# Cross-attention context path: one context buffer instead of two, the key mask moved wholly into the score bias, and an earlier slot for the first value product

A Trainium2 kernel in raw Bass, reviewed for correctness before it was run.

## The reference

~~~python
import numpy as np
import jax
import jax.numpy as jnp
def _softmax(x, axis=-1):
    return jax.nn.softmax(x, axis=axis)
def _gelu(x):
    return jax.nn.gelu(x, approximate=True)
def _silu(x):
    return jax.nn.silu(x)
def _sigmoid(x):
    return jax.nn.sigmoid(x)
def _layernorm(x, axis=-1, eps=1e-05):
    m = jnp.mean(x, axis=axis, keepdims=True)
    v = jnp.var(x, axis=axis, keepdims=True)
    return (x - m) / jnp.sqrt(v + eps)
def _scatter_add(tgt, idx, src, axis=0):
    return tgt.at[idx].add(src)
def _segment_sum(src, seg, n):
    return jax.ops.segment_sum(src, seg, n)
kernel_name = 'mk_decoder_preln_d1_seqx_r8_6795c0'
def setup_inputs(seed: int=0):
    np.random.seed(seed)
    _w = jnp.asarray
    def _rec_inputs():
        import jax
        import jax.numpy as jnp
        _rk = jax.random.key(seed)
        x = 7.22e-05 + 1 * jax.random.normal(jax.random.fold_in(_rk, 1), (128, 64, 128), jnp.float32)
        _lenS = 64 - jax.random.randint(jax.random.fold_in(_rk, 7), (128,), 0, max(1, 64 // 4) + 1, jnp.int32)
        _lenS2 = 64 - jax.random.randint(jax.random.fold_in(_rk, 8), (128,), 0, max(1, 64 // 4) + 1, jnp.int32)
        _ctx_1024P = jax.random.normal(jax.random.fold_in(_rk, 11), (128, 16, 128), jnp.float32)
        _ctx_1024c = jax.random.dirichlet(jax.random.fold_in(_rk, 511), 0.3 * jnp.ones((16,), jnp.float32), (128, 64))
        _ctx_1024t = jnp.einsum('bsk,bkd->bsd', _ctx_1024c, _ctx_1024P)
        _ctx_1024t = _ctx_1024t * jax.lax.rsqrt(jnp.mean(jnp.square(_ctx_1024t)) + 1e-12) * 0.953939
        ctx_1024 = 4.13588e-05 + 0.999923 * (_ctx_1024t + 0.3 * jax.random.normal(jax.random.fold_in(_rk, 611), (128, 64, 128), jnp.float32))
        _validS = jnp.arange(64)[None, :] < _lenS[:, None]
        _validS2 = jnp.arange(64)[None, :] < _lenS2[:, None]
        _causal = jnp.tril(jnp.ones((64, 64), dtype=bool))
        mask_BxS2_if1 = jnp.where(jnp.ones((128, 64), dtype=bool), 1, 0).astype(jnp.int32)
        return (x, ctx_1024, mask_BxS2_if1)
    x, ctx_1024, mask_BxS2_if1 = _rec_inputs()
    def _L0_attn_setup():
        import jax, jax.numpy as jnp
        import numpy as np
        D_MODEL = 128
        N_HEADS = 16
        DH = D_MODEL // N_HEADS
        B, T = (4, 256)
        ROPE_BASE = 10000.0
        EPS = 1e-06
        def _rope(q, k, base=ROPE_BASE):
            half = q.shape[-1] // 2
            freqs = jnp.arange(half, dtype=q.dtype)
            inv_freq = base ** (-freqs / half)
            pos = jnp.arange(q.shape[2], dtype=q.dtype)
            ang = pos[:, None] * inv_freq[None, :]
            c = jnp.cos(ang)[None, None]
            s = jnp.sin(ang)[None, None]
            def rot(x):
                x1 = x[..., :half]
                x2 = x[..., half:2 * half]
                return jnp.concatenate([x1 * c - x2 * s, x1 * s + x2 * c], axis=-1)
            return (rot(q), rot(k))
        def _phi(x):
            return jax.nn.elu(x) + 1.0
        def _forward(x, Wq, Wk, Wv, Wo):
            Bx, Tx, D = x.shape
            H, dh = (N_HEADS, D // N_HEADS)
            q = (x @ Wq.T).reshape(Bx, Tx, H, dh).transpose(0, 2, 1, 3)
            k = (x @ Wk.T).reshape(Bx, Tx, H, dh).transpose(0, 2, 1, 3)
            v = (x @ Wv.T).reshape(Bx, Tx, H, dh).transpose(0, 2, 1, 3)
            q, k = _rope(q, k)
            q = _phi(q)
            k = _phi(k)
            qT = q.transpose(2, 0, 1, 3)
            kT = k.transpose(2, 0, 1, 3)
            vT = v.transpose(2, 0, 1, 3)
            def step(carry, qkv):
                K_sum, KV = carry
                q_t, k_t, v_t = qkv
                K_sum = K_sum + k_t
                KV = KV + k_t[..., :, None] * v_t[..., None, :]
                num = jnp.einsum('bhd,bhde->bhe', q_t, KV)
                den = jnp.maximum(jnp.einsum('bhd,bhd->bh', q_t, K_sum), EPS)
                return ((K_sum, KV), num / den[..., None])
            init = (jnp.zeros((Bx, H, dh), x.dtype), jnp.zeros((Bx, H, dh, dh), x.dtype))
            _, Y = jax.lax.scan(step, init, (qT, kT, vT))
            Y = Y.transpose(1, 0, 2, 3).reshape(Bx, Tx, D)
            return Y @ Wo.T
        key = jax.random.key(seed)
        kx, kq, kk, kv, ko = jax.random.split(key, 5)
        scale = 0.02
        return {'x': jax.random.normal(kx, (B, T, D_MODEL), jnp.float32), 'Wq': jax.random.normal(kq, (D_MODEL, D_MODEL), jnp.float32) * scale, 'Wk': jax.random.normal(kk, (D_MODEL, D_MODEL), jnp.float32) * scale, 'Wv': jax.random.normal(kv, (D_MODEL, D_MODEL), jnp.float32) * scale, 'Wo': jax.random.normal(ko, (D_MODEL, D_MODEL), jnp.float32) * scale}
    _L0_attn_all = _L0_attn_setup()
    _L0_attn_in = {k: v for k, v in _L0_attn_all.items() if k in ('Wq', 'Wk', 'Wv', 'Wo')}
    del _L0_attn_all
    def _L0_xattn_setup():
        import jax, jax.numpy as jnp
        import numpy as np
        import math
        EMBED_DIM = 128
        NUM_HEADS = 16
        D_K = EMBED_DIM // NUM_HEADS
        def _separate_heads(x):
            B, S, _ = x.shape
            return x.reshape(B, S, NUM_HEADS, D_K).transpose(0, 2, 1, 3)
        key = jax.random.key(seed)
        kq, kk, kv = jax.random.split(key, 3)
        B, S, E = (4, 256, EMBED_DIM)
        q = jax.random.normal(kq, (B, S, E), dtype=jnp.float32)
        k = jax.random.normal(kk, (B, S, E), dtype=jnp.float32)
        v = jax.random.normal(kv, (B, S, E), dtype=jnp.float32)
        mask = jnp.ones((B, S), dtype=jnp.int32)
        return {'q': q, 'k': k, 'v': v, 'mask': mask}
    _L0_xattn_all = _L0_xattn_setup()
    _L0_xattn_in = {k: v for k, v in _L0_xattn_all.items() if k in ()}
    del _L0_xattn_all
    def _L0_ffn_setup():
        import jax, jax.numpy as jnp
        import numpy as np
        EPS = 1e-05
        LN_EPS = 1e-05
        NUM_EXPERTS = 8
        TOP_K = 2
        HIDDEN = 128
        INTER = 256
        def _swiglu(x, wg, wu, wd):
            return jax.nn.silu(x @ wg) * (x @ wu) @ wd
        key = jax.random.key(seed)
        ks = jax.random.split(key, 10)
        B, S, H, I, E = (8, 512, HIDDEN, INTER, NUM_EXPERTS)
        std_h = 1.0 / np.sqrt(H)
        std_i = 1.0 / np.sqrt(I)
        return {'x': jax.random.normal(ks[0], (B, S, H), dtype=jnp.float32), 'ln_scale': jnp.ones((H,), dtype=jnp.float32), 'ln_bias': jnp.zeros((H,), dtype=jnp.float32), 'gate_w': jax.random.normal(ks[1], (E, H), dtype=jnp.float32) * 0.01, 'Wg': jax.random.normal(ks[2], (E, H, I), dtype=jnp.float32) * std_h, 'Wu': jax.random.normal(ks[3], (E, H, I), dtype=jnp.float32) * std_h, 'Wd': jax.random.normal(ks[4], (E, I, H), dtype=jnp.float32) * std_i, 'sWg': jax.random.normal(ks[5], (H, I), dtype=jnp.float32) * std_h, 'sWu': jax.random.normal(ks[6], (H, I), dtype=jnp.float32) * std_h, 'sWd': jax.random.normal(ks[7], (I, H), dtype=jnp.float32) * std_i}
    _L0_ffn_all = _L0_ffn_setup()
    _L0_ffn_in = {k: v for k, v in _L0_ffn_all.items() if k in ('ln_scale', 'ln_bias', 'gate_w', 'Wg', 'Wu', 'Wd', 'sWg', 'sWu', 'sWd')}
    del _L0_ffn_all
    return {'x': x, 'ctx_1024': ctx_1024, 'mask_BxS2_if1': mask_BxS2_if1, 'L0_attn_Wq': _L0_attn_in['Wq'], 'L0_attn_Wk': _L0_attn_in['Wk'], 'L0_attn_Wv': _L0_attn_in['Wv'], 'L0_attn_Wo': _L0_attn_in['Wo'], 'L0_ffn_ln_scale': _L0_ffn_in['ln_scale'], 'L0_ffn_ln_bias': _L0_ffn_in['ln_bias'], 'L0_ffn_gate_w': _L0_ffn_in['gate_w'], 'L0_ffn_Wg': _L0_ffn_in['Wg'], 'L0_ffn_Wu': _L0_ffn_in['Wu'], 'L0_ffn_Wd': _L0_ffn_in['Wd'], 'L0_ffn_sWg': _L0_ffn_in['sWg'], 'L0_ffn_sWu': _L0_ffn_in['sWu'], 'L0_ffn_sWd': _L0_ffn_in['sWd']}
def reference(x, ctx_1024, mask_BxS2_if1, L0_attn_Wq, L0_attn_Wk, L0_attn_Wv, L0_attn_Wo, L0_ffn_ln_scale, L0_ffn_ln_bias, L0_ffn_gate_w, L0_ffn_Wg, L0_ffn_Wu, L0_ffn_Wd, L0_ffn_sWg, L0_ffn_sWu, L0_ffn_sWd):
    import jax
    import jax.numpy as jnp
    def _L0_attn_ref(x, Wq, Wk, Wv, Wo):
        import jax, jax.numpy as jnp
        import numpy as np
        D_MODEL = 128
        N_HEADS = 16
        DH = D_MODEL // N_HEADS
        B, T = (4, 256)
        ROPE_BASE = 10000.0
        EPS = 1e-06
        def _rope(q, k, base=ROPE_BASE):
            half = q.shape[-1] // 2
            freqs = jnp.arange(half, dtype=q.dtype)
            inv_freq = base ** (-freqs / half)
            pos = jnp.arange(q.shape[2], dtype=q.dtype)
            ang = pos[:, None] * inv_freq[None, :]
            c = jnp.cos(ang)[None, None]
            s = jnp.sin(ang)[None, None]
            def rot(x):
                x1 = x[..., :half]
                x2 = x[..., half:2 * half]
                return jnp.concatenate([x1 * c - x2 * s, x1 * s + x2 * c], axis=-1)
            return (rot(q), rot(k))
        def _phi(x):
            return jax.nn.elu(x) + 1.0
        def _forward(x, Wq, Wk, Wv, Wo):
            Bx, Tx, D = x.shape
            H, dh = (N_HEADS, D // N_HEADS)
            q = (x @ Wq.T).reshape(Bx, Tx, H, dh).transpose(0, 2, 1, 3)
            k = (x @ Wk.T).reshape(Bx, Tx, H, dh).transpose(0, 2, 1, 3)
            v = (x @ Wv.T).reshape(Bx, Tx, H, dh).transpose(0, 2, 1, 3)
            q, k = _rope(q, k)
            q = _phi(q)
            k = _phi(k)
            qT = q.transpose(2, 0, 1, 3)
            kT = k.transpose(2, 0, 1, 3)
            vT = v.transpose(2, 0, 1, 3)
            def step(carry, qkv):
                K_sum, KV = carry
                q_t, k_t, v_t = qkv
                K_sum = K_sum + k_t
                KV = KV + k_t[..., :, None] * v_t[..., None, :]
                num = jnp.einsum('bhd,bhde->bhe', q_t, KV)
                den = jnp.maximum(jnp.einsum('bhd,bhd->bh', q_t, K_sum), EPS)
                return ((K_sum, KV), num / den[..., None])
            init = (jnp.zeros((Bx, H, dh), x.dtype), jnp.zeros((Bx, H, dh, dh), x.dtype))
            _, Y = jax.lax.scan(step, init, (qT, kT, vT))
            Y = Y.transpose(1, 0, 2, 3).reshape(Bx, Tx, D)
            return Y @ Wo.T
        return _forward(x, Wq, Wk, Wv, Wo)
    def _L0_xattn_ref(q, k, v, mask):
        import jax, jax.numpy as jnp
        import numpy as np
        import math
        EMBED_DIM = 128
        NUM_HEADS = 16
        D_K = EMBED_DIM // NUM_HEADS
        def _separate_heads(x):
            B, S, _ = x.shape
            return x.reshape(B, S, NUM_HEADS, D_K).transpose(0, 2, 1, 3)
        B, S, E = q.shape
        Q = _separate_heads(q)
        K = _separate_heads(k)
        V = _separate_heads(v)
        scale = 1.0 / math.sqrt(D_K)
        scores = jnp.einsum('bhqd,bhkd->bhqk', Q, K) * scale
        scores = jnp.where(mask[:, None, None, :] == 0, jnp.float32(-1000000000.0), scores)
        attn = jax.nn.softmax(scores, axis=-1)
        context = jnp.einsum('bhqk,bhkd->bhqd', attn, V)
        context = context.transpose(0, 2, 1, 3).reshape(B, S, E)
        return context
    def _L0_ffn_ref(x, ln_scale, ln_bias, gate_w, Wg, Wu, Wd, sWg, sWu, sWd):
        import jax, jax.numpy as jnp
        import numpy as np
        EPS = 1e-05
        LN_EPS = 1e-05
        NUM_EXPERTS = 8
        TOP_K = 2
        HIDDEN = 128
        INTER = 256
        def _swiglu(x, wg, wu, wd):
            return jax.nn.silu(x @ wg) * (x @ wu) @ wd
        B, S, H = x.shape
        xf = x.reshape(-1, H)
        mu = jnp.mean(xf, axis=-1, keepdims=True)
        var = jnp.var(xf, axis=-1, keepdims=True)
        xn = (xf - mu) * jax.lax.rsqrt(var + LN_EPS) * ln_scale + ln_bias
        logits = xn @ gate_w.T
        probs = jax.nn.softmax(logits, axis=-1)
        tk_probs, tk_idx = jax.lax.top_k(probs, TOP_K)
        tk_probs = tk_probs / (jnp.sum(tk_probs, axis=-1, keepdims=True) + EPS)
        onehot = tk_idx[..., None] == jnp.arange(NUM_EXPERTS)[None, None, :]
        w = jnp.sum(tk_probs[..., None] * onehot.astype(tk_probs.dtype), axis=1)
        out = _swiglu(xf, sWg, sWu, sWd)
        for e in range(NUM_EXPERTS):
            out = out + w[:, e:e + 1] * _swiglu(xf, Wg[e], Wu[e], Wd[e])
        return out.reshape(B, S, H)
    x = x + _L0_attn_ref(_layernorm(x, axis=-1), L0_attn_Wq, L0_attn_Wk, L0_attn_Wv, L0_attn_Wo)
    x = x + _L0_xattn_ref(_layernorm(x, axis=-1), ctx_1024, ctx_1024, mask_BxS2_if1)
    x = x + _L0_ffn_ref(_layernorm(x, axis=-1), L0_ffn_ln_scale, L0_ffn_ln_bias, L0_ffn_gate_w, L0_ffn_Wg, L0_ffn_Wu, L0_ffn_Wd, L0_ffn_sWg, L0_ffn_sWu, L0_ffn_sWd)
    return x
_drawn_inputs = setup_inputs
def setup_inputs(seed=0):
    import zlib
    import numpy as np
    out = dict(_drawn_inputs(seed))
    spreads = {'L0_ffn_ln_scale': (1.0, 0.2), 'L0_ffn_ln_bias': (0.0, 0.1)}
    factors = {'L0_attn_Wq': 32.277, 'L0_attn_Wk': 27.642}
    for name, (base, spread) in spreads.items():
        noise = np.random.default_rng([zlib.crc32(name.encode()), seed]).standard_normal(out[name].shape)
        drawn = base * np.exp(spread * noise) if base else spread * noise
        out[name] = jnp.asarray(drawn.astype(out[name].dtype))
    for name, factor in factors.items():
        out[name] = (out[name] * factor).astype(out[name].dtype)
    return out
~~~

## The kernel before

This version passed the check below.

Parts that the change does not touch are left out, as marked.

~~~python
import numpy as np
import concourse.bass as bass
from concourse import mybir
from contextlib import ExitStack
F32 = mybir.dt.float32
BF16 = mybir.dt.bfloat16
F32R = mybir.dt.float32r
I32 = mybir.dt.int32
ALU = mybir.AluOpType
ACT = mybir.ActivationFunctionType
AX = mybir.AxisListType.X
P = 128
SEQS, T, D = 128, 64, 128
TOKENS = SEQS * T
H, DH = 16, 8
HALF = DH // 2
TILES = TOKENS // P
GT = 4
GROUPS = TILES // GT
GS = GT * P // T
GN = GT * P
R, C = 8, 2
NP = GS // 2
RH = R // 2
PN = 2 * R * T
TQ = T // 2
QUARTERS = [(s, q) for s in range(2) for q in (0, TQ)]
E9 = DH + 1
SHARED_FROM = GROUPS + 2
BEHIND = 4
RING = 4
E, INTER, TOP = 8, 256, 2
CH = INTER // P
LN_EPS, DEN_EPS, TOP_EPS = 1e-5, 1e-6, 1e-5
SCALE = DH ** -0.5
MASKED = -1e9 / SCALE
NEVER = -3e38
TAKEN = 3e38
UNROLL = 15
PARTS = (8, 4, 2, 2)
NPART = len(PARTS)
PART_END = [sum(PARTS[:n + 1]) for n in range(NPART)]
EARLY = PART_END[-2]
SEGS = NPART * E
PART_TILES = [(TOP * GN * n + E * (P - 1)) // P for n in PART_END]
TILE_MAX = PART_TILES[-1]
REGION = TOKENS + P
SPARE = TILE_MAX - TOP * TOKENS // P
SPARE_AT = E * REGION
ROWS = SPARE_AT + SPARE * P
SUM_EVERY = 3
HALVES = -(-TILE_MAX // P)
PAIRED = 14
BT = 2 * GT
# ... lines 55 to 60 left out
BATCHES = batch_number(GROUPS - 1) + 1
# ... lines 62 to 65 left out
    return first_sent(s - 1)
def early_steps():
    steps = []
    for n, ready in enumerate(PART_TILES[:-1]):
        for _ in range(PARTS[n]):
            steps.append(max(ready + UNROLL - 1, steps[-1] + SUM_EVERY if steps else 0))
    return steps
SUM_AT = early_steps()
LOAD_STEPS = max(TILE_MAX, SUM_AT[-1] + 1)
ROW = D + 2
NOWHERE = 1 << 20
LAG = 6
PAD_BEHIND = 12
E_RING = 6
TILE_BITS = 7
C_STEPS = 18
X_FIRST = 4 * GT
ROW_SLOTS = 4
B_LOADS = 4
SET_ZERO, SET_DVE = 9, 7
Y_RING = 4
SB_ALIGN = 32
CONST = {"ident": P, "late": T, "cos": HALF, "turn": C * HALF, "row": RH, "half": C, "order": E, "before": P,
         "region": E, "place": GT * TOP, "upto": E * E, "share": C, "tile": HALVES, "tile_at": HALVES, "expert_step": SEGS}
CONST_AT = dict(zip(CONST, np.cumsum([0, *CONST.values()])[:-1].tolist()))
CONST_N = sum(CONST.values())
def shape_constants():
    c = np.zeros((P, CONST_N), np.float32)
    def part(name):
        return c[:, CONST_AT[name]:CONST_AT[name] + CONST[name]]
    p = np.arange(P)
    part("ident")[:] = np.eye(P)
    part("late")[:] = np.where((p % T)[:, None] < np.arange(T)[None, :], NEVER, 0.0)
    inv = np.float32(10000.0) ** (-np.arange(HALF, dtype=np.float32) / np.float32(HALF))
    ang = (p % T).astype(np.float32)[:, None] * inv[None, :].astype(np.float32)
    part("cos")[:] = np.cos(ang)
    part("turn")[:] = np.concatenate([-np.sin(ang), np.sin(ang)], axis=1)
    part("row")[:] = (p // DH % RH)[:, None] == np.arange(RH)[None, :]
    part("half")[:] = (p // T)[:, None] == np.arange(C)[None, :]
    part("order")[:] = np.arange(E, 0, -1)[None, :]
    part("before")[:] = p[:, None] < p[None, :]
    part("region")[:] = np.arange(E)[None, :] * REGION
    n = np.arange(GT * TOP)
    part("place")[:] = p[:, None] * GT * TOP + n[None, :]
    part("share")[:] = np.where((p % C)[:, None] == np.arange(C)[None, :], MASKED, 0.0)
    part("upto")[:] = np.tril(np.ones((E, E))).reshape(1, -1)
    numbers = p[:, None] + P * np.arange(HALVES)[None, :]
# ... lines 113 to 120 left out
def decoder_block(nc, x, ctx, mask, wq, wk, wv, wo, ln_scale, ln_bias, gate_w, wg, wu, wd, swg, swu, swd,
                  consts, out):
    routed = nc.dram_tensor("routed", [ROWS, ROW], F32, kind="Internal").ap()
    mixed = nc.dram_tensor("mixed", [TOP * TOKENS, D], F32, kind="Internal").ap()
    with ExitStack() as stack:
        def sb(name, shape, dt=F32):
            room_of[name] = -(-nc.sbuf_base // SB_ALIGN) * SB_ALIGN
            return stack.enter_context(nc.sbuf_tensor(name, shape, dt))
# ... lines 129 to 131 left out
        pair_x = stack.enter_context(nc.psum_tensor("pair_x", [P, PN], F32))
        pair_y = stack.enter_context(nc.psum_tensor("pair_y", [P, PN], F32))
        banks = [pair[:, n * 512:(n + 1) * 512] for pair in (pair_x, pair_y) for n in range(2)]\
            + [stack.enter_context(nc.psum_tensor(f"bank{n}", [P, 512], F32)) for n in range(4, 8)]
        A_O, B_O, FRONT0, FRONT1 = 4, 5, 6, 7
        S_UP, S_O = ((0, 1), (2, 3)), (4, 5)
        F_UP, F_HT, F_X, F_O = (0, 1), (3, 4), (2, 6), (5, 7)
        X = sb("X", [P, TILES, D])
# ... lines 140 to 158 left out
        ident, late, cos, turn, row, halves, order = (
            const(n) for n in ("ident", "late", "cos", "turn", "row", "half", "order"))
        a_stat = sb("a_stat", [P, GT, 6])
        ac_mv = sb("ac_mv", [P, 2 * GT, 2])
# ... lines 163 to 167 left out
        a_xn = sb("a_xn", [P, GT, D])
        a_xnT = sb("a_xnT", [P, GN])
        qk = sb("qk", [P, GT * 2 * D])
        rot = sb("rot", [P, GT * 2 * D])
        phi = sb("phi", [P, GT * 2 * D])
        qT = sb("qT", [P, 2, GN])
        KQ = sb("KQ", [P, E * 2 * INTER])
        Kt, Qt = (KQ[:, n * 2 * GN:(n + 1) * 2 * GN].rearrange("p (m n) -> p m n", m=2) for n in range(2))
        Vblk = sb("Vblk", [P, 2, GS, R, C, E9])
        Qblk = sb("Qblk", [P, RING, 2, RH, T])
        Am = sb("Am", [P, 2, 2, 2, RH, T])
        a_rec = sb("a_rec", [P, 2, R * C])
        a_y = sb("a_y", [P, GT, D])
        a_yT = sb("a_yT", [P, GN])
        b_stat = sb("b_stat", [P, GT, 6])
        b_mv = sb("b_mv", [P, GT, 2])
        bc_rs = sb("bc_rs", [P, 2 * GT])
        b_rs, c_rs2 = (bc_rs[:, n * GT:(n + 1) * GT] for n in range(2))
        b_nm = sb("b_nm", [P, GT])
        b_xn = sb("b_xn", [P, GT, D])
        ctxP = sb("ctxP", [P, GT, D])
        ctxD = sb("ctxD", [P, GS, D])
        maskB = sb("maskB", [P, GN], I32)
        ctxT = sb("ctxT", [P, 2, GN])
        mask_rows = sb("mask_rows", [P, SEQS // T, T], I32)
        bias = sb("bias", [P, SEQS // T, C, T], BF16)
        Kblk = sb("Kblk", [P, RING, 2, RH, T])
        Cblk = sb("Cblk", [P, 2, GS, 2, C, RH // 2, 2, E9])
        mx = sb("mx", [P, 2, 2 * R])
        Ex = sb("Ex", [P, 2, 2, 2, RH, T])
        ExT = sb("ExT", [P, 2, 2, R // 2, C, T])
        b_rec = sb("b_rec", [P, 2, R * C])
        c_stat = sb("c_stat", [P, GT, 6])
        c_row = sb("c_row", [P, ROW_SLOTS, GT, TOP, ROW])
        c_p = sb("c_p", [P, BT, E])
        c_q = sb("c_q", [P, BT, E])
        c_t = sb("c_t", [P, BT, E])
        c_min = sb("c_min", [P, TOP, BT])
        c_pick = sb("c_pick", [P, TOP, BT, E])
        c_sel = sb("c_sel", [P, BT, E], BF16)
        c_m = sb("c_m", [P, BT])
        c_best = sb("c_best", [P, TOP + 1, BT])
        c_hit = sb("c_hit", [P, TOP + 1, BT, E])
        c_e = c_hit[:, TOP]
        c_idx = sb("c_idx", [P, ROW_SLOTS, GT, TOP], I32)
        c_place = sb("c_place", [P, GT, TOP])
        c_base = sb("c_base", [P, SEGS])
# ... lines 215 to 242 left out
        WUP_N = E * 2 * INTER
# ... lines 244 to 248 left out
        s_x_hi = in_room_of("qk", "s_x_hi", [P, 2, GN], F32R)
        s_x_lo = in_room_of("rot", "s_x_lo", [P, 2, GN], F32R)
        shared_up_hi = in_room_of("a_xn", "shared_up_hi", [P, 2, INTER], F32R)
        shared_up_lo = in_room_of("a_xnT", "shared_up_lo", [P, 2, INTER], F32R)
# ... lines 253 to 255 left out
        y_rooms = (Cblk[:].rearrange("p m b i c r q e -> p (m b i c r q e)"), Kblk[:].rearrange("p m s r n -> p (m s r n)"))
        y_in = [y_rooms[u // 2][:, u % 2 * TOP * GN:(u % 2 + 1) * TOP * GN] for u in range(Y_RING)]
        names = """w_in g_in x_in0 x_in1 x_in2 con_in s_in m_in ffw_in set_z set_ps set_cp set_gT set_g set_ps2 set_d
            a_st a_ag ac_pw ac_rsd a_xnd a_xnT_ps a_xnTd a_qk_ps a_qkd a_v_ps a_vd a_r2 a_r1 a_mn a_ex a_ph
            a_qT_ps a_kT_ps a_qb a_s a_am a_av a_rc a_yd a_yT_ps a_yTd a_o a_x1
            b_st b_ag b_mn bc_pw b_rsd b_xnd b_qT_ps b_qcd b_in b_cT_ps b_cTd b_bi b_kb b_cb b_s b_mx b_sb
            b_e b_eT_ps b_eTd b_av b_rc b_qt b_yd
            c_st c_ag c_xf c_cp c_var c_xfT_ps c_xfTd c_lg_ps c_lgd c_ch c_ex c_seld
            c_ps c_posd c_read c_idxd c_put c_next c_tick c_sc0 c_sc1 c_sc2 c_sc3
            t_ch t_all t_T t_done t_spare t_padded
            s_xh s_xl s_up s_si s_hd s_dn s_ac
            f_xT_ps f_xTd f_xTl w_hi w_lo f_up f_si f_hd f_hT_ps f_hTd f_dn f_yd
            y_ad y_sum y_st""".split()
        S = {n: stack.enter_context(nc.semaphore(n)) for n in names}
        c_sc = [S["c_sc0"], S["c_sc1"], S["c_sc2"], S["c_sc3"]]
        f_in = [stack.enter_context(nc.semaphore(f"f_in{u}")) for u in range(UNROLL)]
        f_out = [stack.enter_context(nc.semaphore(f"f_out{u}")) for u in range(UNROLL)]
        y_ld = [stack.enter_context(nc.semaphore(f"y_ld{u}")) for u in range(Y_RING)]
        block = stack.enter_context(nc.Block())
        tok = x.rearrange("(t s) k d -> (s k) t d", s=2)
        tok_out = out.rearrange("(t s) k d -> (s k) t d", s=2)
        ctx_v = ctx.rearrange("b k d -> k b d")
        ctx_p = ctx.rearrange("(t s) k d -> (s k) t d", s=2)
        mixed_v = mixed.rearrange("(g p n) d -> g p (n d)", p=P, n=GT * TOP)
        def group(i):
            return bass.ds(i * GT, GT)
        def steps(step):
            for s in range(-3, GROUPS + BEHIND + 1):
                step(s, s % 2)
        def pair_before(g, j):
            return (g, j - 1) if j else (g - 1, NP - 1)
        def s_before(s, n):
            return isinstance(s, int) and s < n
        def s_is_last(s):
            return isinstance(s, int) and s == GROUPS + BEHIND - 1
        def shared_of(s, k):
            return (s - SHARED_FROM) * GS + k - 2 if isinstance(s, int) else -GS
        def routed_slots(slot):
            for n in range(TILE_MAX + LAG):
                slot(*divmod(n, UNROLL))
        def tile_of(t, u, back):
            n = t * UNROLL + u - back
            return divmod(n, UNROLL) if 0 <= n < TILE_MAX else None
        def turns_of(u, tiles):
            return len(range(u, tiles, UNROLL))
        @block.sync
        def _(sp):
            sp.dma_start(X[:, 0:GT, :], tok[:, 0:GT, :]).then_inc(S["x_in0"], 16)
            sp.dma_start(con[:, :], consts).then_inc(S["con_in"], 16)
            for n, w in enumerate((wq, wk, wv, wo)):
                sp.dma_start(a_xn[:, n, :], w).then_inc(S["w_in"], 16)
            sp.dma_start(b_xn[0:E, 0, :], gate_w).then_inc(S["g_in"], 16)
            sp.dma_start(lnp[:, 0:1], ln_scale.rearrange("(d a) -> d a", a=1)).then_inc(S["g_in"], 16)
            sp.dma_start(lnp[:, 1:2], ln_bias.rearrange("(d a) -> d a", a=1)).then_inc(S["g_in"], 16)
            sp.dma_start(X[:, GT:X_FIRST, :], tok[:, GT:X_FIRST, :]).then_inc(S["x_in1"], 16)
            def load_ctx(j):
                sp.dma_start(ctxP[:, :, :], ctx_p[:, group(j), :]).then_inc(S["b_in"], 16)
                for half in range(2):
                    sp.dma_start(ctxD[half * T:(half + 1) * T, :, :],
                                 ctx_v[:, bass.ds(j * GS, GS), :]).then_inc(S["b_in"], 16)
                sp.dma_start(maskB[:, :], mask[bass.ds(j * GS, GS), :].rearrange("b k -> (b k)")
                             .rearrange("(o n) -> o n", o=1).to_broadcast([P, GN])).then_inc(S["b_in"], 16)
            for half in range(2):
                sp.dma_start(mask_rows[half * T:(half + 1) * T, :, :], mask.rearrange("(n p) k -> p n k", p=T))\
                    .then_inc(S["m_in"], 16)
            load_ctx(0)
            sp.dma_start(X[:, X_FIRST:TILES, :], tok[:, X_FIRST:TILES, :]).then_inc(S["x_in2"], 16)
            for n, w in enumerate((swg, swu)):
                sp.dma_start(shared_up_w[:, n, :], w).then_inc(S["s_in"], 16)
            sp.dma_start(shared_down_w[:, :, :], swd.rearrange("(c i) d -> i c d", c=CH)).then_inc(S["s_in"], 16)
            sp.wait_ge(S["set_z"], 2)
            sp.wait_ge(S["set_d"], SET_DVE)
            sp.dma_start(routed[SPARE_AT:ROWS, :].rearrange("(n p) f -> p n f", p=P),
                         pad[:, :].rearrange("p (o f) -> p o f", o=1).to_broadcast([P, SPARE, ROW]))\
                .then_inc(S["t_spare"], 16)
            with sp.Fori(1, GROUPS) as j:
                sp.wait_ge(S["con_in"], 16)
                sp.wait_ge(S["b_cT_ps"], j)
                sp.wait_ge(S["b_cb"], 4 * j)
                sp.wait_ge(S["b_cTd"], j)
                load_ctx(j)
            sp.wait_ge(S["a_s"], NP * GROUPS)
# ... lines 338 to 343 left out
            def pad_lists():
                for e in range(E):
                    at = sp.value_load(t_pad[0:1, e:e + 1], min_val=e * REGION, max_val=(e + 1) * REGION - P)
                    sp.dma_start(routed[bass.ds(at, P), :], pad[:, :]).then_inc(S["t_padded"], 16)
            def load_tile(n):
                t, u = divmod(n, UNROLL)
                at = sp.value_load(tile_entry(0, n), min_val=0, max_val=ROWS - P)
                if t:
                    sp.wait_ge(f_out[u], 16 * t)
                sp.dma_start(f_x[:, u, :], routed[bass.ds(at, P), :]).then_inc(f_in[u], 16)
            def load_mixed(i):
                u = i % Y_RING
# ... lines 356 to 358 left out
            def store(i):
                sp.wait_ge(S["y_sum"], i + 1)
                sp.dma_start(tok_out[:, group(i), :], X[:, group(i), :]).then_inc(S["y_st"], 16)
            sp.wait_ge(S["t_ch"], 1)
            sp.wait_ge(S["s_dn"], PAD_BEHIND)
# ... lines 364 to 390 left out
        def _(pe):
# ... lines 392 to 397 left out
            def gate_T():
                pe.wait_ge(S["g_in"], 3 * 16)
                pe.transpose(banks[1][:, 0:E], b_xn[0:E, 0, :], ident[0:E, 0:E]).then_inc(S["set_gT"], 1)
            def gate_bias():
                pe.wait_ge(S["set_z"], 1)
# ... lines 403 to 415 left out
            def a_project(f, h):
                if on(h):
                    pe.wait_ge(S["b_cTd"], h + 1)
                elif f >= 1:
                    pe.wait_ge(S["a_ph"], 2 * f)
# ... lines 421 to 444 left out
            def a_q_T(f, h, c):
# ... lines 446 to 451 left out
                else:
                    pe.wait_ge(S["a_vd"], C * f + C)
                turned_T(FRONT1, 0).then_inc(S["a_qT_ps"], 1)
            def a_k_T(f, h, d):
                pe.wait_ge(S["a_r1"], f + 1)
# ... lines 457 to 484 left out
            def b_mask_of(b, j):
                n, row = divmod(GS * b + 2 * j, T)
                for i in range(2):
                    half = slice(i * T, (i + 1) * T)
                    pe.matmul(banks[2 + i][:, :].rearrange("p (s r n) -> p s r n", s=2, r=RH),
                              couple[half, row // 2:row // 2 + 1].to_broadcast([T, P]),
                              bias[half, n, :, :].rearrange("p s (r n) -> p s r n", r=1).to_broadcast([T, 2, RH, T]),
                              start=True, stop=False)
            def quarter_scores(first_bank, stationary, moving, j, s, q, half, par):
                rows = slice(q * DH * RH, (q + 1) * DH * RH)
                return pe.matmul(banks[first_bank + q // C][half * T:(half + 1) * T, s * RH * T:(s + 1) * RH * T],
# ... lines 496 to 532 left out
            def a_out_T(h, f, d):
# ... lines 534 to 538 left out
                for t in range(GT):
                    ins = pe.transpose(banks[FRONT0][:, t * P:(t + 1) * P], a_y[:, t, :], ident)
                ins.then_inc(S["a_yT_ps"], 1)
            def a_out(h, f):
                if on(f):
                    pe.wait_ge(S["a_vd"], C * f + C)
                else:
                    pe.wait_ge(S["b_cTd"], h + 1)
                pe.wait_ge(S["a_yTd"], h + 1)
                for t in range(GT):
                    ins = pe.matmul(banks[FRONT1][:, t * D:(t + 1) * D], a_yT[:, t * P:(t + 1) * P], woT[:, :],
                                    start=True, stop=True)
                ins.then_inc(S["a_o"], 1)
            def b_ctx_T(h, a):
                pe.wait_ge(S["b_in"], B_LOADS * 16 * (h + 1))
                if not isinstance(h, int) or h >= 1:
                    pe.wait_ge(S["b_qcd"], h)
                else:
                    pe.wait_ge(S["a_ph"], 2 * a + 1)
                for b in range(GS // 2):
                    ins = pe.transpose(banks[FRONT1][:, b * P:(b + 1) * P], ctxP[:, b, :], ident)
                ins.then_inc(S["b_cT_ps"], 1)
            def b_norm_T(h, f):
                pe.wait_ge(S["b_xnd"], GT * h + GT)
                if on(f):
                    pe.wait_ge(S["a_ph"], 2 * f + 1)
                for t in range(GT):
                    ins = pe.transpose(banks[FRONT1][:, t * P:(t + 1) * P], b_xn[:, t, :], ident)
                ins.then_inc(S["b_qT_ps"], 1)
            def b_probs_T(b, j, a, a_j):
                pe.wait_ge(S["b_e"], NP * b + j + 1)
                if on(a):
                    pe.wait_ge(S["a_am"], NP * a + a_j + 1)
                else:
                    pe.wait_ge(S["b_eTd"], NP * b + j)
                for s in range(2):
                    for rp in range(R // 2):
                        ins = pe.transpose(banks[s][:, rp * P:(rp + 1) * P],
                                           Ex[:, j % 2, rp // 2, s, rp % 2 * 2:rp % 2 * 2 + 2, :]
                                           .rearrange("p r n -> p (r n)"), ident)
                ins.then_inc(S["b_eT_ps"], 1)
            def b_values(b, j, par):
                pe.wait_ge(S["b_eTd"], NP * b + j + 1)
                if j == NP // 2:
# ... lines 583 to 660 left out
            def step(s, par):
# ... lines 662 to 675 left out
                if on(b - 1):
                    b_values(b - 1, 3, odd)
                scores(a, b, 1, par)
                if on(h):
# ... lines 680 to 683 left out
                    a_project_v(f)
                if f == 0:
                    gate_bias()
                if on(b):
                    b_probs_T(b, 0, a, 1)
                if on(a):
                    a_values(a, 0, par)
                if s_is_last(s) and on(d):
                    c_positions(d, h)
                if on(h):
                    a_out(h, f)
                shared(s, 2)
                scores(a, b, 2, par)
                shared(s, 3)
                if on(a):
                    a_values(a, 1, par)
                if not s_is_last(s) and on(d) and batch_of(d):
                    c_positions(d, h)
                if on(f):
                    a_k_T(f, h, d)
                shared(s, 4)
                if on(c):
                    c_norm_T(c, h, odd)
                if on(b):
                    b_values(b, 0, par)
                if on(b):
                    b_probs_T(b, 1, a, 2)
                if on(f):
                    a_q_T(f, h, c)
                shared(s, 5)
                if s_is_last(s):
                    tile_table_T()
                shared(s, 6)
                if on(b):
                    b_values(b, 1, par)
                scores(a, b, 3, par)
                if on(a):
                    a_values(a, 2, par)
                if on(b):
                    b_probs_T(b, 2, a, 3)
                if on(c):
                    c_logits(c, f, d)
                if on(a):
# ... lines 727 to 741 left out
            def tile_T(t, u):
                n = t * UNROLL + u
                pe.wait_ge(f_in[u], 16 * t + 16)
                if n >= 2:
                    pe.wait_ge(S["f_xTl"], n - 1)
                pe.transpose(banks[F_X[n % 2]][:, 0:P], f_x[:, u, 0:D], ident).then_inc(S["f_xT_ps"], 1)
            def load_expert(t, u):
                pe.reg_load(experts[(t * UNROLL + u) % E_RING], tile_entry(1, t * UNROLL + u))
# ... lines 750 to 792 left out
        def _(act):
# ... lines 794 to 812 left out
            def a_qk_evac(f):
                if since(f, 1):
                    act.wait_ge(S["a_ph"], 2 * f)
                for m, bank in enumerate((FRONT1, FRONT0)):
                    act.wait_ge(S["a_qk_ps"], 2 * f + m + 1)
                    act.copy(qk[:, m * GN:(m + 1) * GN], banks[bank][:, :]).then_inc(S["a_qkd"], 1)
            def a_v_evac(f, par):
                if since(f, 2):
# ... lines 821 to 845 left out
            def b_context(h, par, i):
                act.wait_ge(S["b_in"], B_LOADS * 16 * (h + 1))
                if since(h, 2):
                    act.wait_ge(S["b_av"], NP * (h - 1))
# ... lines 850 to 858 left out
            def b_norm_evac(h, par):
                act.wait_ge(S["b_qT_ps"], h + 1)
                if since(h, 2):
                    act.wait_ge(S["b_s"], NP * (h - 1))
                act.copy(Qt[:, par, :], banks[FRONT1][:, :]).then_inc(S["b_qcd"], 1)
            def b_exp(b, j):
                act.wait_ge(S["b_sb"], NP * b + j + 1)
                probs = Ex[:, j % 2].rearrange("p i s r n -> p (i s r n)")
                act.activation(probs, probs, ACT.Exp, scale=SCALE).then_inc(S["b_e"], 1)
            def b_probs_evac(b, j):
                act.wait_ge(S["b_eT_ps"], NP * b + j + 1)
# ... lines 870 to 877 left out
            def c_norm_evac(c, par):
                act.wait_ge(S["c_xfT_ps"], c + 1)
                act.copy(xfT[:, c * GN:(c + 1) * GN], banks[FRONT1][:, :]).then_inc(S["c_xfTd"], 1)
            def c_second_row(c, par):
                act.wait_ge(S["c_xf"], GT * c + GT)
# ... lines 883 to 887 left out
            def s_high(i):
# ... lines 889 to 892 left out
                act.wait_ge(S["c_xfTd"], i + 1)
                act.copy(s_x_hi[:, i % 2, :], xfT[:, i * GN:(i + 1) * GN]).then_inc(S["s_xh"], 1)
            def s_silu(i):
                for c in range(CH):
# ... lines 897 to 1009 left out
            for i in range(EARLY, GROUPS):
                act.wait_ge(S["y_sum"], i + 1)
                act.dma_start(tok_out[:, group(i), :], X[:, group(i), :]).then_inc(S["y_st"], 16)
        @block.gpsimd
        def _(pool):
# ... lines 1015 to 1025 left out
            def a_c_rsqrt(e, c):
# ... lines 1027 to 1037 left out
                pool.tensor_tensor(rs, ac_mv[:, lo:hi, 1], epsilon[:, lo:hi], ALU.add).then_inc(S["ac_pw"], 1)
                pool.tensor_tensor(nm, ac_mv[:, lo:hi, 0], minus_one[:, lo:hi], ALU.mult).then_inc(S["ac_pw"], 1)
                pool.wait_ge(S["ac_pw"], 3 * n - 1)
                pool.tensor_tensor(rs, rs, minus_half[:, lo:hi], ALU.pow).then_inc(S["ac_pw"], 1)
                pool.wait_ge(S["ac_pw"], 3 * n)
                pool.tensor_tensor(nm, nm, rs, ALU.mult).then_inc(S["ac_rsd"], 1)
            def b_c_rsqrt(h, c):
                lo, hi = (0 if on(h) else GT), (2 * GT if on(c) else GT)
                n = h + 1
                if on(c):
                    pool.wait_ge(S["ac_rsd"], c + 6)
                    pool.tensor_tensor(c_rs2, c_mv[:, :, 1], c_rs, ALU.mult).then_inc(S["c_var"], 1)
                if on(h):
                    pool.wait_ge(S["b_ag"], GT * h + GT)
                    if h:
                        pool.wait_ge(S["b_xnd"], GT * h)
                    pool.tensor_tensor(b_nm[:, :], b_mv[:, :, 0], minus_one[:, 0:GT], ALU.mult).then_inc(S["b_mn"], 1)
                if on(c):
                    pool.wait_ge(S["c_var"], 3 * c + 1)
                    pool.tensor_tensor(c_rs2, c_rs2, c_rs, ALU.mult).then_inc(S["c_var"], 1)
                if on(h):
                    pool.tensor_tensor(b_rs, b_mv[:, :, 1], epsilon[:, 0:GT], ALU.add).then_inc(S["b_mn"], 1)
# ... lines 1060 to 1066 left out
                if on(h):
                    pool.wait_ge(S["bc_pw"], n)
                    pool.tensor_tensor(b_nm[:, :], b_nm[:, :], b_rs, ALU.mult).then_inc(S["b_rsd"], 1)
            def build(dst, src, j):
                both = src[:, 2 * j * T:2 * (j + 1) * T].rearrange("p (s r n) -> p s r n", s=2, r=1)
# ... lines 1072 to 1078 left out
            def b_block(g, j, par):
                if j == 0:
                    pool.wait_ge(S["b_cTd"], g + 1)
                if since(g, 1):
                    pool.wait_ge(S["b_s"], NP * (g - 1) + j + 1)
                build(Kblk, ctxT[:, par, :], j).then_inc(S["b_kb"], 1)
            def a_rope(f):
                pool.wait_ge(S["a_qkd"], 2 * f + 2)
# ... lines 1087 to 1090 left out
                for half in range(2):
                    pool.tensor_tensor(dst[:, :, half, :], src[:, :, 1 - half, :],
                                       turn[:, half * HALF:(half + 1) * HALF].rearrange("p (o f) -> p o f", o=1)
                                       .to_broadcast([P, GT * 2 * H, HALF]),
                                       ALU.mult).then_inc(S["a_r2"], 1)
            def c_destination(d, par):
                pool.wait_ge(S["c_cp"], d + 1)
# ... lines 1098 to 1103 left out
                pool.wait_ge(S["c_put"], d + 1)
                pool.tensor_scalar(c_place[:, :, :], c_place[:, :, :], float(TOP * GN), None, ALU.add).then_inc(S["c_next"], 1)
            def c_scatter(d, par, k):
                if k == 0:
# ... lines 1108 to 1126 left out
            def split_weights(e):
                pool.wait_ge(S["ffw_in"], (2 + CH) * 16)
                pool.wait_ge(S["s_up"], CH * (WUP_N // GN))
                pool.tensor_copy(wup_hi[:, e, :, :], wup[:, e]).then_inc(S["w_hi"], 1)
                pool.wait_ge(S["w_hi"], e + 2)
# ... lines 1132 to 1233 left out
        def _(dve):
# ... lines 1235 to 1254 left out
            def gate_scaled():
                dve.wait_ge(S["g_in"], 3 * 16)
                dve.wait_ge(S["set_gT"], 1)
                dve.wait_ge(S["set_z"], 1)
                dve.tensor_scalar(gateT[:, :], banks[1][:, 0:E], lnp[:, 0:1], None, ALU.mult).then_inc(S["set_g"], 1)
                dve.tensor_scalar(rot[:, P:P + E], banks[1][:, 0:E], lnp[:, 1:2], None, ALU.mult).then_inc(S["set_g"], 1)
                dve.wait_ge(S["set_ps2"], 1)
            def a_feature(f, par):
                dve.wait_ge(S["a_ex"], f + 1)
                if since(f, 2):
                    dve.wait_ge(S["a_qb"], NP * (f - 1))
                    dve.wait_ge(S["a_s"], NP * (f - 1))
                for m, (bank, dst) in enumerate(((FRONT1, qT[:, par, :]), (FRONT0, Kt[:, par, :]))):
                    dve.scalar_tensor_tensor(dst, banks[bank][:, :], 0.0, qk[:, m * GN:(m + 1) * GN], ALU.max, ALU.add)\
                        .then_inc(S["a_ph"], 1)
            def a_divide(g, m):
                dve.wait_ge(S["a_av"], NP * g + (m + 1) * (NP // 2))
                num = banks[A_O][:, 0:2 * H * E9].rearrange("p (t n e) -> p t n e", t=2, e=E9)
                dve.reciprocal(a_rec[:, :, :], num[:, :, :, DH]).then_inc(S["a_rc"], 1)
                dve.wait_ge(S["a_rc"], 2 * g + m + 1)
                if m == 0 and since(g, 1):
                    dve.wait_ge(S["a_yT_ps"], g)
                dve.scalar_tensor_tensor(a_y[:, 2 * m:2 * m + 2, :].rearrange("p t (n e) -> p t n e", e=DH),
                                         a_rec[:, :, :].rearrange("p t (n o) -> p t n o", o=1).to_broadcast([P, 2, H, DH]),
                                         1.0 / DEN_EPS, num[:, :, :, 0:DH], ALU.min, ALU.mult).then_inc(S["a_yd"], 1)
            def a_residual(h):
                dve.wait_ge(S["a_o"], h + 1)
                xs = X[:, group(h), :]
                dve.tensor_tensor(xs, xs, banks[FRONT1][:, :].rearrange("p (t d) -> p t d", t=GT), ALU.add)\
                    .then_inc(S["a_x1"], 1)
                dve.wait_ge(S["a_x1"], h + 1)
            def b_statistics(h):
                statistics(h, x_tile(h), b_stat, b_mv, S["b_st"], S["b_ag"], S["b_rsd"], h)
            def b_context(h, par):
                dve.wait_ge(S["b_cT_ps"], h + 1)
                dve.wait_ge(S["b_in"], B_LOADS * 16 * (h + 1))
                if since(h, 2):
                    dve.wait_ge(S["b_s"], NP * (h - 1))
                dve.scalar_tensor_tensor(ctxT[:, par, :], maskB[:, :], 0.0, banks[FRONT1][:, :], ALU.not_equal, ALU.mult)\
                    .then_inc(S["b_cTd"], 1)
            def b_shift(b, j):
                dve.wait_ge(S["b_s"], NP * b + j + 1)
                scores = pair_y[:, :].rearrange("p (r n) -> p r n", n=T)
                dve.tensor_reduce(mx[:, j % 2, :], scores, AX, ALU.max).then_inc(S["b_mx"], 1)
                dve.wait_ge(S["b_mx"], NP * b + j + 1)
                if since(b, 1) or j >= 2:
                    dve.wait_ge(S["b_eT_ps"], NP * b + j - 1)
                dve.tensor_tensor(Ex[:, j % 2].rearrange("p i s r n -> p (i s r) n"), scores,
                                  mx[:, j % 2, :].rearrange("p (r o) -> p r o", o=1).to_broadcast([P, 2 * R, T]),
                                  ALU.subtract).then_inc(S["b_sb"], 1)
            def b_divide(g, m):
                dve.wait_ge(S["b_av"], NP * g + (m + 1) * (NP // 2))
                num = banks[B_O][:, 0:2 * H * E9].rearrange("p (t n e) -> p t n e", t=2, e=E9)
                dve.reciprocal(b_rec[:, :, :], num[:, :, :, DH]).then_inc(S["b_rc"], 1)
                dve.wait_ge(S["b_rc"], 2 * g + m + 1)
                quotient = num[:, :, :, 0:DH]
                dve.tensor_tensor(quotient, quotient,
                                  b_rec[:, :, :].rearrange("p t (n o) -> p t n o", o=1).to_broadcast([P, 2, H, DH]),
                                  ALU.mult).then_inc(S["b_qt"], 1)
                dve.wait_ge(S["b_qt"], 2 * g + m + 1)
                xs = X[:, bass.ds(g * GT + 2 * m, 2), :].rearrange("p t (n e) -> p t n e", e=DH)
                dve.tensor_tensor(xs, xs, quotient, ALU.add).then_inc(S["b_yd"], 1)
                if m == 1:
# ... lines 1318 to 1329 left out
            def c_softmax(c):
# ... lines 1331 to 1333 left out
                logits = banks[FRONT0][:, 0:GT * E].rearrange("p (t e) -> p t e", e=E)
                dve.tensor_tensor(c_p[:, at:at + GT, :], logits, per_token(c_rs2, GT), ALU.mult).then_inc(S["c_lgd"], 1)
                if batch_of(c):
                    n, chain = c_chain(c)
# ... lines 1338 to 1376 left out
            def c_index(d):
# ... lines 1378 to 1388 left out
                dve.tensor_tensor(c_hit[:, 0:TOP, 0:n, :], c_pick[:, :, 0:n, :],
                                  at.rearrange("p (o t) e -> p o t e", o=1).to_broadcast([P, TOP, n, E]),
                                  ALU.mult).then_inc(S["c_read"], 1)
                dve.wait_ge(S["c_read"], 2 * b + 2)
                dve.tensor_reduce(c_idx[:, slots_of(d), :, :].rearrange("p s t n -> p n (s t)"), c_hit[:, 0:TOP, 0:n, :], AX, ALU.max)\
# ... lines 1394 to 1437 left out
            def tile_table():
                dve.wait_ge(S["t_T"], 1)
                dve.tensor_copy(t_tab[:, :, :].rearrange("p k t -> p (k t)"), banks[FRONT1][0:1, 0:2 * HALVES * P]).then_inc(S["t_done"], 1)
            def s_low(i):
                if i >= 2:
# ... lines 1443 to 1561 left out
            dve.wait_ge(S["set_z"], 2)
            dve.memset(pad[:, D + 1:D + 2].bitcast(I32), NOWHERE).then_inc(S["set_d"], 1)
            dve.wait_ge(S["con_in"], 16)
            dve.tensor_copy(before[:, :], const("before")).then_inc(S["set_d"], 1)
            dve.tensor_copy(never[:, :, :], late.rearrange("p (o n) -> p o n", o=1).to_broadcast([P, C, T]))\
                .then_inc(S["set_d"], 1)
            dve.tensor_tensor(query[:, :], ident[:, 0:T], ident[:, T:2 * T], ALU.add).then_inc(S["set_d"], 1)
            dve.wait_ge(S["set_d"], 4)
            one_of_two = query[:, :].rearrange("p (m c) -> p c m", c=C)
# ... lines 1571 to 1581 left out
            def hidden(t, u):
                dve.wait_ge(S["f_si"], t * UNROLL + u + 1)
                dve.tensor_tensor(f_h[:, u % 3, :], f_sg[:, u % 3, :], banks[F_UP[(t * UNROLL + u) % 2]][:, INTER:2 * INTER],
                                  ALU.mult).then_inc(S["f_hd"], 1)
            def hidden_evac(t, u):
                dve.wait_ge(S["f_hT_ps"], t * UNROLL + u + 1)
# ... lines 1588 to 1610 left out
_INS = ["x", "ctx_1024", "mask_BxS2_if1", "L0_attn_Wq", "L0_attn_Wk", "L0_attn_Wv", "L0_attn_Wo", "L0_ffn_ln_scale",
        "L0_ffn_ln_bias", "L0_ffn_gate_w", "L0_ffn_Wg", "L0_ffn_Wu", "L0_ffn_Wd", "L0_ffn_sWg", "L0_ffn_sWu",
        "L0_ffn_sWd"]
def kernel(**inputs):
# ... lines 1615 to 1620 left out
    for name in _INS:
        a = _np.ascontiguousarray(inputs[name])
        arrays[f"in_{name}"] = a
        args.append(nc.dram_tensor(f"in_{name}", a.shape, _mybir.dt.from_np(a.dtype), kind="ExternalInput").ap())
    a = shape_constants()
    arrays["shape_constants"] = a
    args.append(nc.dram_tensor("shape_constants", a.shape, _mybir.dt.from_np(a.dtype), kind="ExternalInput").ap())
    args.append(nc.dram_tensor("block_out", (SEQS, T, D), _mybir.dt.float32, kind="ExternalOutput").ap())
# ... lines 1629 to 1632 left out
~~~

## The change

The change drops the second context copy `ctxP` and the broadcast mask `maskB`, so each group needs two context DMAs instead of four. The transposed keys now come from `ctxD`, which already holds every sequence on both partition halves, through eight 64-row transposes that alternate halves. The key mask acts only through the bias matmul, whose constant becomes -1e15 so that a masked score loses its q·k part entirely. On the tensor engine, `b_values(b, 0, par)` moves ahead of `a_k_T`, to fill time spent waiting for the rotary step.

~~~diff
--- before.py
+++ after.py
@@ -32,9 +32,9 @@
 E, INTER, TOP = 8, 256, 2
 CH = INTER // P
 LN_EPS, DEN_EPS, TOP_EPS = 1e-5, 1e-6, 1e-5
 SCALE = DH ** -0.5
-MASKED = -1e9 / SCALE
+MASKED = -1e15
 NEVER = -3e38
 TAKEN = 3e38
 UNROLL = 15
 PARTS = (8, 4, 2, 2)
@@ -80,9 +80,9 @@
 TILE_BITS = 7
 C_STEPS = 18
 X_FIRST = 4 * GT
 ROW_SLOTS = 4
-B_LOADS = 4
+B_LOADS = 2
 SET_ZERO, SET_DVE = 9, 7
 Y_RING = 4
 SB_ALIGN = 32
 CONST = {"ident": P, "late": T, "cos": HALF, "turn": C * HALF, "row": RH, "half": C, "order": E, "before": P,
@@ -184,11 +184,9 @@
         bc_rs = sb("bc_rs", [P, 2 * GT])
         b_rs, c_rs2 = (bc_rs[:, n * GT:(n + 1) * GT] for n in range(2))
         b_nm = sb("b_nm", [P, GT])
         b_xn = sb("b_xn", [P, GT, D])
-        ctxP = sb("ctxP", [P, GT, D])
         ctxD = sb("ctxD", [P, GS, D])
-        maskB = sb("maskB", [P, GN], I32)
         ctxT = sb("ctxT", [P, 2, GN])
         mask_rows = sb("mask_rows", [P, SEQS // T, T], I32)
         bias = sb("bias", [P, SEQS // T, C, T], BF16)
         Kblk = sb("Kblk", [P, RING, 2, RH, T])
@@ -274,9 +272,8 @@
         block = stack.enter_context(nc.Block())
         tok = x.rearrange("(t s) k d -> (s k) t d", s=2)
         tok_out = out.rearrange("(t s) k d -> (s k) t d", s=2)
         ctx_v = ctx.rearrange("b k d -> k b d")
-        ctx_p = ctx.rearrange("(t s) k d -> (s k) t d", s=2)
         mixed_v = mixed.rearrange("(g p n) d -> g p (n d)", p=P, n=GT * TOP)
         def group(i):
             return bass.ds(i * GT, GT)
         def steps(step):
@@ -308,14 +305,11 @@
             sp.dma_start(lnp[:, 0:1], ln_scale.rearrange("(d a) -> d a", a=1)).then_inc(S["g_in"], 16)
             sp.dma_start(lnp[:, 1:2], ln_bias.rearrange("(d a) -> d a", a=1)).then_inc(S["g_in"], 16)
             sp.dma_start(X[:, GT:X_FIRST, :], tok[:, GT:X_FIRST, :]).then_inc(S["x_in1"], 16)
             def load_ctx(j):
-                sp.dma_start(ctxP[:, :, :], ctx_p[:, group(j), :]).then_inc(S["b_in"], 16)
                 for half in range(2):
                     sp.dma_start(ctxD[half * T:(half + 1) * T, :, :],
                                  ctx_v[:, bass.ds(j * GS, GS), :]).then_inc(S["b_in"], 16)
-                sp.dma_start(maskB[:, :], mask[bass.ds(j * GS, GS), :].rearrange("b k -> (b k)")
-                             .rearrange("(o n) -> o n", o=1).to_broadcast([P, GN])).then_inc(S["b_in"], 16)
             for half in range(2):
                 sp.dma_start(mask_rows[half * T:(half + 1) * T, :, :], mask.rearrange("(n p) k -> p n k", p=T))\
                     .then_inc(S["m_in"], 16)
             load_ctx(0)
@@ -554,10 +548,11 @@
                 if not isinstance(h, int) or h >= 1:
                     pe.wait_ge(S["b_qcd"], h)
                 else:
                     pe.wait_ge(S["a_ph"], 2 * a + 1)
-                for b in range(GS // 2):
-                    ins = pe.transpose(banks[FRONT1][:, b * P:(b + 1) * P], ctxP[:, b, :], ident)
+                for b in range(GS):
+                    half = slice(b % 2 * T, (b % 2 + 1) * T)
+                    ins = pe.transpose(banks[FRONT1][:, b * T:(b + 1) * T], ctxD[half, b, :], ident[half, half])
                 ins.then_inc(S["b_cT_ps"], 1)
             def b_norm_T(h, f):
                 pe.wait_ge(S["b_xnd"], GT * h + GT)
                 if on(f):
@@ -698,15 +693,15 @@
                 if on(a):
                     a_values(a, 1, par)
                 if not s_is_last(s) and on(d) and batch_of(d):
                     c_positions(d, h)
+                if on(b):
+                    b_values(b, 0, par)
                 if on(f):
                     a_k_T(f, h, d)
                 shared(s, 4)
                 if on(c):
                     c_norm_T(c, h, odd)
-                if on(b):
-                    b_values(b, 0, par)
                 if on(b):
                     b_probs_T(b, 1, a, 2)
                 if on(f):
                     a_q_T(f, h, c)
@@ -1286,13 +1281,11 @@
             def b_statistics(h):
                 statistics(h, x_tile(h), b_stat, b_mv, S["b_st"], S["b_ag"], S["b_rsd"], h)
             def b_context(h, par):
                 dve.wait_ge(S["b_cT_ps"], h + 1)
-                dve.wait_ge(S["b_in"], B_LOADS * 16 * (h + 1))
                 if since(h, 2):
                     dve.wait_ge(S["b_s"], NP * (h - 1))
-                dve.scalar_tensor_tensor(ctxT[:, par, :], maskB[:, :], 0.0, banks[FRONT1][:, :], ALU.not_equal, ALU.mult)\
-                    .then_inc(S["b_cTd"], 1)
+                dve.tensor_copy(ctxT[:, par, :], banks[FRONT1][:, :]).then_inc(S["b_cTd"], 1)
             def b_shift(b, j):
                 dve.wait_ge(S["b_s"], NP * b + j + 1)
                 scores = pair_y[:, :].rearrange("p (r n) -> p r n", n=T)
                 dve.tensor_reduce(mx[:, j % 2, :], scores, AX, ALU.max).then_inc(S["b_mx"], 1)
~~~

## The check

The check is the build for the chip, then a run in the instruction-level simulator with its race detector on. The run must end, and the outputs must be finite and agree with the reference within bounds. The ways it can end:

A. it passes
B. a data race: two accesses to the same memory (SBUF, PSUM or DRAM) that nothing orders, a PSUM bank conflict among them
C. a semaphore race: a wait that different increments can meet, or an increment or clear that is not ordered with a wait and can change what the wait sees
D. deadlock or hang: instructions wait on each other for ever, whether the build finds the cycle, the simulator stops, or the run times out
E. NaN or inf turns up in an output or on the way
F. wrong values: finite, but they differ from the reference by more than the check allows
G. a read of memory that was never written or still holds another tile's data, or an access out of bounds
H. the build refuses the kernel: no space, an operand or instruction that the hardware rules do not allow, or a check of the builder such as low-precision accumulation
I. the chip stops the program with an error

## The review, before the run

**Layout of the transposed context.** `ctxD[half*T + k, b, d]` holds sequence `j*GS + b` on both halves. The transpose of `ctxD[half, b, :]` is [128, 64] and lands at columns `b*T`. The old tile `ctxP[:, b, :]` put sequence 2b+s at `b*128 + s*64`. Both place local sequence n at 64n, so `ctxT` is unchanged.

`ident[half, half]` is a true 64×64 identity for both halves. Operand and identity start on the same partition, 0 or 64. The kernel already uses a 64-row operand at partition 64 in `couple[half, ...]`.

**Reuse of `ctxD`.** It gains the tensor engine as a reader. Before `load_ctx(j)`, sync waits on `S["b_cT_ps"], j` and `S["b_cb"], 4 * j`. These cover the transposes and the scalar engine's `Cblk` work, so the refill is ordered after the visible readers.

**Counts on `b_in`.** Two DMAs of 16 give 32 per group, and both visible waits use `B_LOADS * 16 * (h + 1)` with `B_LOADS = 2`. Group j's loads start only after the readers of group j-1 passed 32·j, so no later DMA can fill an earlier wait. The vector engine lost its own `b_in` wait, but it no longer reads a DMA target. It waits on `b_cT_ps`, which the tensor engine raises after its own `b_in` wait.

**PSUM bank FRONT1.** `b_ctx_T` still writes all 512 columns and raises `b_cT_ps` on the last transpose. The evacuation and its `b_cTd` increment are unchanged in number. Nothing accumulates in this group.

**Row tiles.** Consecutive transposes now use rows 0–63 and 64–127 and write the same bank and the same quadrants. The Trainium skill's PSUM page says that writes from different row tiles into one bank and quadrant can collide when they overlap on silicon. `b_mask_of` puts its two halves in `banks[2 + i]`, and the shown score indexing also separates row halves by bank. This is the real hardware worry. All the writes come from one in-order engine to disjoint columns, so a detector that compares engines and DMAs sees nothing unordered. One that models row-tile overlap would report it.

**The moved `b_values(b, 0)`.** Its `b_eTd >= 4b+1` cannot newly block while `a` is on. `scores(a, b, 2, par)` runs earlier and, while `a` is on, rewrites banks 0 and 1, which hold the transposed probabilities of pair 0, so that evacuation must already have been awaited.

The doubtful part is `banks[B_O]`. `b_divide(b-1, 1)` must finish reading it before the new write. The visible code shows an extra condition only for `j == NP // 2`. If pair 0 has no explicit wait, the old order may have borrowed one from `c_norm_T(c)` with c = b-1, which now comes later. `scores(a, b, 2)` needs `pair_y` released by `b_shift(b, 1)`. That covers the divide if the vector engine divides before that shift, which is likely because the divide starts the next layer norm. The hidden lines leave this open.

No cycle appears. The divide needs only `b_values(b-1, 3)`, issued at the top of the step.

**Mask numerics.** With -1e15 the fp32 spacing is about 6.7e7, so q·k vanishes. A fully masked row becomes uniform, as in the reference; in a partly masked one the masked scores exponentiate to zero. The bf16 bias holds -1e15 as a finite number. The test mask is all ones, so the bias is zero and the removed multiply was by one.

**Memory.** Two buffers of 2 KiB per partition disappear, so later addresses move. The visible overlays match their rooms: `s_x_hi` needs 1024 words and `qk` has 1024; `shared_up_hi` needs 512 and `a_xn` has 512. A hidden overlay naming `ctxP` or spanning into it would break, but none is visible.

**Least trust:** the row-tile alternation into one bank, then the `B_O` ordering for pair 0.

Chances: A 66%, B 20%, C 1%, D 4%, E 1%, F 3%, G 1%, H 3%, I 1%.

Forecast: A

## The result

The version failed with a data race.

~~~text
PsumBankConflict: PSUM bank conflict (core 0): PE WRITE(bank7) and the earlier PE WRITE(bank7) both use PSUM bank 7, partitions 0-31, and nothing orders them: the earlier instruction is PE instruction #265 and engine PE is only synchronized with PE instructions through #190. PSUM collision: two Tensor Engine matmuls from different row tiles (stationary operands at SBUF partitions 0 and 64, tiling mode 64x128) write the same PSUM bank quadrant (partitions 0-127 and 0-127) without ordering. The PE array runs different row tiles of one tiling mode concurrently; on trn2 this is NRT error 1004 (PSUM_COLLISION) at 4 or more fp32 columns per matmul and silently wrong sums at 1-2 columns. Order the two with a semaphore wait, or put them on different banks. (neuron-cc's scheduler fences such pairs, in a pass concourse does not run; Tile serializes the accesses to each PSUM bank.)
Prior Instruction I-2681 :  PE Matmult wait:S[a_ph]>=3 out=[dt.float32@bank7_set:[[512, 128], [1, 64]]] in=[dt.float32@con_set:[[464, 64], [1, 64]], dt.float32@ctxD_set:[[1024, 64], [1, 128]]] start_tensor_calc=True stop_tensor_calc=True is_transpose=True tile_size=(64, 128) tile_position=(0, 0) 
Current Instruction I-2682 :  PE Matmult out=[dt.float32@bank7_set+64:[[512, 128], [1, 64]]] in=[dt.float32@con_set+29760:[[464, 64], [1, 64]], dt.float32@ctxD_set+65664:[[1024, 64], [1, 128]]] start_tensor_calc=True stop_tensor_calc=True is_transpose=True tile_size=(64, 128) tile_position=(64, 0) 
~~~

## The repair

A later version passed the same check. Against the failing version:

~~~diff
--- before.py
+++ after.py
@@ -544,20 +544,19 @@
                                     start=True, stop=True)
                 ins.then_inc(S["a_o"], 1)
             def b_ctx_T(h, a):
                 pe.wait_ge(S["b_in"], B_LOADS * 16 * (h + 1))
                 if not isinstance(h, int) or h >= 1:
                     pe.wait_ge(S["b_qcd"], h)
                 else:
                     pe.wait_ge(S["a_ph"], 2 * a + 1)
                 for b in range(GS):
-                    half = slice(b % 2 * T, (b % 2 + 1) * T)
-                    ins = pe.transpose(banks[FRONT1][:, b * T:(b + 1) * T], ctxD[half, b, :], ident[half, half])
+                    ins = pe.transpose(banks[FRONT1][:, b * T:(b + 1) * T], ctxD[0:T, b, :], ident[0:T, 0:T])
                 ins.then_inc(S["b_cT_ps"], 1)
             def b_norm_T(h, f):
                 pe.wait_ge(S["b_xnd"], GT * h + GT)
                 if on(f):
                     pe.wait_ge(S["a_ph"], 2 * f + 1)
                 for t in range(GT):
                     ins = pe.transpose(banks[FRONT1][:, t * P:(t + 1) * P], b_xn[:, t, :], ident)
                 ins.then_inc(S["b_qT_ps"], 1)
             def b_probs_T(b, j, a, a_j):
~~~

## Why

The fault lies in the rewritten loop of `b_ctx_T`. It takes `half = slice(b % 2 * T, (b % 2 + 1) * T)`, and each trip transposes `ctxD[half, b, :]` into `banks[FRONT1][:, b * T:(b + 1) * T]`. Even trips read partitions 0–63 and odd trips read 64–127, so consecutive transposes occupy different row tiles of the PE array. All eight write the one bank `FRONT1`, which is 7, on all 128 partitions.

The tool's operands identify the first two trips for group 0. The prior instruction carries `wait:S[a_ph]>=3`. That is `pe.wait_ge(S["a_ph"], 2 * a + 1)` with a = 1, on the branch taken only when h is 0. It writes bank 7 from column 0 with `tile_position=(0, 0)`, which is trip b = 0.

The current instruction writes at `+64`, with `ctxD_set+65664` and `con_set+29760`. A row of `ctxD` is 1024 words, so 65664 = 64·1024 + 128, which is partition 64 and b = 1. A row of `con` is 464 words, so 29760 = 64·464 + 64, which is `ident[64:128, 64:128]`. Its tile position is (64, 0), and it has no wait.

Nothing separates the two writes. The earlier one is PE instruction #265, while PE is synchronized with its own instructions only through #190. Program order on one engine does not count here, because the array runs different row tiles of one tiling mode concurrently. Disjoint columns do not help either, because the collision is judged by bank and quadrant, and both writes cover partitions 0–127.

The version before did not have this hazard. `pe.transpose(banks[FRONT1][:, b * P:(b + 1) * P], ctxP[:, b, :], ident)` used all 128 rows, so there was only one row tile.

The repair changes one operation: every trip now reads `ctxD[0:T, b, :]` with `ident[0:T, 0:T]`. All eight transposes share the row tile at partition 0, so no two of them are writes from different row tiles. The values stay the same, because both DMAs in `load_ctx` copy the same `ctx_v` slice into the two halves of `ctxD`.

This is a cure and does not merely silence the check, since the condition the message names no longer exists. The output columns, the bank, the single `b_cT_ps` increment and every wait are untouched.

The rest of the change survives in the passing version: `MASKED = -1e15`, `B_LOADS = 2`, the removal of `ctxP` and `maskB`, the `tensor_copy` into `ctxT`, and the earlier `b_values(b, 0, par)`. None of these caused this failure, and together they pass with the repair in place.

Only the first pair was reported. That the later odd and even neighbours would be reported in turn follows from the loop, but was not run. Alternating the halves with a second bank or with a semaphore wait between them, as the message suggests, was also not run.

## On a chip

Yes, harm is to be expected on a chip. The Trainium skill's page "PSUM — Partial Sum Buffer" records that two TensorE writes from different row tiles of one tiling mode into one bank and quadrant raise error 1004 at four or more fp32 columns, and these write 64 each; this kernel itself was not run on a chip.

## The review in hindsight

The review found the cause, called it "the real hardware worry", ranked it as least trusted, and still forecast A with B at 20%.

The step that misled the forecast is: "All the writes come from one in-order engine to disjoint columns, so a detector that compares engines and DMAs sees nothing unordered." The forecast rested on a detector blind to pairs on one engine, although the next sentence of the review allowed for one that "models row-tile overlap". For the blind detector it let issue order and disjoint columns stand in for ordering, although its own previous sentences said that such writes can collide by bank and quadrant.

The evidence was in view. The check counts a PSUM bank conflict under B. `b_mask_of` sends its halves to `banks[2 + i]`, and `quarter_scores` uses `first_bank + q // C`, so both keep row halves in separate banks. Counting 64 fp32 columns per transpose would have put the pair past the four columns at which the page records error 1004.

The run contradicts none of the other findings: the layout, the `b_in` counts and the moved `b_values`, whose `B_O` doubt did not come true, all remain unchanged in the version that passed. The mask constant remains too, but the all-ones test mask does not exercise the review's mask numerics.

## What to carry to other kernels

When a full-height TensorE operand is split into partition slices, note the start partition of each slice and the PSUM bank and quadrants it writes. Two different row tiles of one tiling mode must not write one bank and quadrant unordered: a semaphore wait, an explicit drain, or separate banks or quadrants cures it; program order on the engine and disjoint columns are not enough. If both halves hold the same data, reading one half throughout keeps those writes on one row tile.
